# A change to a kernel

A Trainium2 kernel in raw Bass. Each change is traced through the code before it is run; then its result is given, and at the end why.

## The inputs

The reference program's inputs, by name, type and shape:

~~~text
x: float32 [64, 64, 256]
ctx_1024: float32 [64, 64, 128]
fside_BxSx2_0: float32 [64, 64, 2]
L0_attn_Wq: float32 [256, 256]
L0_attn_bq: float32 [256]
L0_attn_Wk: float32 [256, 256]
L0_attn_bk: float32 [256]
L0_attn_Wv: float32 [256, 256]
L0_attn_bv: float32 [256]
L0_attn_Wo: float32 [256, 256]
L0_attn_bo: float32 [256]
L0_xattn_Wq: float32 [256, 256]
L0_xattn_Wkv: float32 [128, 512]
L0_xattn_Wout: float32 [256, 256]
L0_xattn_bout: float32 [256]
L0_ffn_w_gate: float32 [1024, 256]
L0_ffn_w_up: float32 [1024, 256]
L0_ffn_w_down: float32 [256, 1024]
~~~

## The kernel

This version passes the check below. Parts that the changes do not touch are left out, as marked.

~~~python
from contextlib import ExitStack
import concourse.bass as bass
from concourse import mybir
F32 = mybir.dt.float32
F32R = mybir.dt.float32r
F16 = mybir.dt.float16
BF16 = mybir.dt.bfloat16
ALU = mybir.AluOpType
ACT = mybir.ActivationFunctionType
AX_X = mybir.AxisListType.X
P = 128
SEQ = 64
NSEQ = 64
E = 256
CTX = 128
HID = 1024
TOK = 256
NT = NSEQ * SEQ // TOK
BPT = TOK // SEQ
NG = 8
EC = E // P
VW = 64
LN_EPS = 1e-5
M_CLAMP = 60000.0
# ... lines 25 to 32 left out
        self.turn, self.parity = turn, parity
        self.n = turn * 2 + parity
    def back(self, k):
        m = self.parity - k
        return Tile(self.turn + m // 2 if m >= 0 else self.turn - (-m + 1) // 2, m % 2)
def there(t, tiles=NT):
    return not isinstance(t.n, int) or 0 <= t.n < tiles
def nth(t, per_tile, k):
    return t.n * per_tile + k
def dmas(t, count):
    return (t.turn + 1) * (16 * count)
def is_slot(s, n):
    return isinstance(s.n, int) and s.n == n
def waits_alone(eng):
    eng.nop(nofuse=True)
def run_slots(eng, slot, loop_from, last, tiles=NT, first=0):
# ... lines 49 to 53 left out
        for parity in range(2):
# ... lines 55 to 60 left out
class Weights:
    def __init__(self, nc, ctx, name, dram, scale):
        self.nc, self.name, self.dram, self.scale = nc, name, dram, scale
# ... lines 64 to 68 left out
        self.hi_done = ctx.enter_context(nc.semaphore(f"{name}_high"))
# ... lines 70 to 83 left out
    def split_high(self, act, p):
        n, k = self.pieces[p]
        act.wait_ge(self.loaded[n], 16)
        self.nc.scalar.activation(self.hi[n][:, k], self.raw[n][:, k], ACT.Copy,
                                  scale=self.scale.get(n, 1.0)).then_inc(self.hi_done, 1)
# ... lines 89 to 96 left out
class RotaryTables:
    ROWS = 4 * NT
    def __init__(self, nc, ctx, pos_dram, freq_dram, table):
        def sb(name, shape):
            return ctx.enter_context(nc.sbuf_tensor(f"r_{name}", shape, F32))
        self.nc, self.pos_dram, self.freq_dram = nc, pos_dram, freq_dram
        self.by_channel = table.rearrange("(a r) t k n -> r k a t n", r=2)
        self.pos, self.turns, self.cos, self.minus_sin = (
            sb(n, [self.ROWS, TOK]) for n in ("pos", "turns", "cos", "minus_sin"))
# ... lines 106 to 111 left out
    def angles(self, dve):
        nc, pos, turns, cos, step = self.nc, self.pos, self.turns, self.cos, self.step
        dve.wait_ge(self.loaded, 32)
        nc.vector.tensor_scalar(pos[:], pos[:], self.freq[:, 0:1], None, ALU.mult).then_inc(step, 1)
        dve.wait_ge(step, 1)
        nc.vector.tensor_scalar(turns[:], pos[:], INV_TWO_PI, ROUND, ALU.mult, ALU.add).then_inc(step, 1)
        dve.wait_ge(step, 2)
        nc.vector.tensor_scalar(turns[:], turns[:], ROUND, None, ALU.subtract).then_inc(step, 1)
        for k, part in enumerate(TWO_PI):
            dve.wait_ge(step, 3 + k)
            nc.vector.scalar_tensor_tensor(pos[:], turns[:], -part, pos[:], ALU.mult, ALU.add).then_inc(step, 1)
# ... lines 123 to 125 left out
        nc.vector.scalar_tensor_tensor(cos[:], pos[:], -1.0, pos[:], ALU.mult, ALU.max).then_inc(step, 1)
        dve.wait_ge(step, 8)
        nc.vector.tensor_scalar(cos[:], cos[:], -1.0, HALF_PI, ALU.mult, ALU.add).then_inc(step, 1)
# ... lines 129 to 132 left out
    def negative(self, dve):
        dve.wait_ge(self.sined, 2)
        self.nc.vector.tensor_scalar(self.minus_sin[:], self.pos[:], -1.0, None, ALU.mult).then_inc(self.step, 1)
# ... lines 136 to 141 left out
def attention(nc, heads, d_head, rope, src, kv_src, weights, x_out, consts, tables=None, ahead=()):
    G = heads // NG
    SPLIT = 3 * d_head * G
    CONST = 0 if rope else SELF_CONST
    ROWS_M = SPLIT + CONST
    ROWS_X = ROWS_M + 1
    NX = heads * SEQ // 512
    MCOL = NG * BPT * G // 2
    VS = 2 * (d_head + 1)
    OW = 28 if rope else VW
    KC = 1 if rope else EC
    pre = "x" if rope else "s"
    with ExitStack() as ctx:
        def sb(name, shape, dt):
            return ctx.enter_context(nc.sbuf_tensor(f"{pre}_{name}", shape, dt))
        def ps(name, shape):
            return ctx.enter_context(nc.psum_tensor(f"{pre}_{name}", shape, F32))
        def sem(name):
            return ctx.enter_context(nc.semaphore(f"{pre}_{name}"))
        wq, wk, wv, wo = (weights[n] for n in ("wq", "wk", "wv", "wo"))
        qin = None if rope else [sb(f"qin{i}", [P, EC, TOK], F32) for i in range(2)]
        kvin = [sb(f"kvin{i}", [P, KC, TOK], F32) for i in range(2)] if rope else None
        tok_in = [sb(f"tok{i}", [P, 2, E], F32) for i in range(2)]
        tok_a = [sb(f"toka{i}", [P, 2, E], F32) for i in range(2)] if rope else None
        kv_hi = [sb(f"kv_hi{i}", [P, KC, TOK], F32R) for i in range(2)]
        kv_lo = [sb(f"kv_lo{i}", [P, KC, TOK], F32R) for i in range(2)]
        q_hi = [sb("q_hi", [P, EC, TOK], F32R)] if rope else kv_hi
        q_lo = [sb("q_lo", [P, EC, TOK], F32R)] if rope else kv_lo
        qk16 = sb("qk16", [P, 2, 2, EC, TOK], F16)
        if rope:
            cs = [sb(f"cs{i}", [P, 2, TOK], F32) for i in range(2)]
            rot = sb("rot", [P, 2, 3, EC, TOK], F32)
        K3 = [sb(f"K3{i}", [ROWS_X, NG, TOK], F16) for i in range(2)]
        Qr = sb("Qr", [SPLIT, NG, TOK], F16)
        head_rows = sb("head_rows", [SPLIT, G], F32)
        Q3 = [sb(f"Q3{i}", [ROWS_X, NG, BPT, G * SEQ], F16) for i in range(2)]
        Vb = [sb(f"Vb{i}", [P, 2, heads * VS + VW], F32) for i in range(2)]
        PT = [sb(f"PT{i}", [P, heads * SEQ], F32) for i in range(2)]
        mx = sb("mx", [P, MCOL], F32)
        mT = sb("mT", [MCOL, P], F16)
        rec = sb("rec", [P, 2, heads // 2, 2], F32)
        On = sb("On", [P, 2, 2, E // 2], F32)
        aT_hi, aT_lo = sb("aT_hi", [P, 2, 2, P], F32R), sb("aT_lo", [P, 2, 2, P], F32R)
        y = sb("y", [P, 2, E], F32)
# ... lines 186 to 191 stand in the diff
        ident = sb("ident", [P, P], F32)
        if not rope:
            ident_bf = sb("identb", [P, P], BF16)
# ... lines 195 to 198 left out
            bqk = sb("bqk", [P, 2, EC], F32)
        psX = [ps(f"psX{i}", [P, 512]) for i in range(2)]
        psM = [ps(f"psM{i}", [P, 512]) for i in range(2)]
        psJ = [ps(f"psJ{i}", [P, 512]) for i in range(2)]
# ... lines 203 to 205 left out
        s_cs = [sem(f"cos_sin_loaded{i}") for i in range(2)]
# ... lines 207 to 210 left out
        s_split = sem("inputs_split")
        s_qkproj = sem("qk_projected")
        s_hi = sem("qk_high")
        s_lo = sem("qk_low")
        s_vproj = sem("v_projected")
        s_vb = sem("v_placed")
# ... lines 217 to 223 stand in the diff
        s_mt = sem("maxima_copied")
        s_mrow = [sem(f"shift_rows{i}") for i in range(2)]
        s_xscore = sem("scores")
        s_exp = sem("probs")
        s_pv = sem("pv_done")
        s_rec = sem("sums_inverted")
        s_on = sem("normalised")
        s_atr = sem("attn_transposed")
        s_ahi = sem("attn_high")
        s_alo = sem("attn_low")
        s_proj = sem("out_projected")
        s_xb = sem("residual_biased")
        s_y = sem("residual_added")
        s_stat = sem("stats_done")
# ... lines 238 to 243 stand in the diff
            s_xtr = sem("input_transposed")
            s_xhi = sem("input_high")
            s_xlo = sem("input_low")
# ... lines 247 to 253 stand in the diff
        hi_per = 2 if rope else 4
        STEPS = 2 * NX
        i_chunk = [slice(SEQ * b, SEQ * (b + 1)) for b in range(BPT)]
        const_loads = [(bo_bc[:], consts["bo"]), (ident[:], consts["ident"]), (head_rows[:], consts["head_rows"])]
        if not rope:
            const_loads += [(mask_raw[:, 0], consts["mask_q"]), (mask_raw[:, 1], consts["mask_k"]), (bv_bc[:], consts["bv"]), (bqk[:], consts["bqk"])]
        for i in range(2):
            const_loads += [(K3[i][SPLIT:ROWS_X, :, :], consts["k_rows"])]
            if not rope:
                const_loads += [(Q3[i][SPLIT:ROWS_M], consts["q_rows"])]
        def aT_ps():
            return psJ[0][:, 0:2 * P].rearrange("p (b r q) -> p b r q", b=2, r=2)
        def po(pr):
            return psO[:, pr, 0:OW * heads // 2].rearrange("p (h w) -> p h w", w=OW)[:, :, 0:2 * (d_head + 1)].rearrange(
                "p h (b e) -> p h b e", e=d_head + 1)
        def cs_of(n):
            return consts["cs"][n].rearrange("(o c) m -> o c m", o=1).to_broadcast([P // 8, 8, 2 * TOK])
        def ahead_pieces(s):
            k = s.n - (NT - 2) if isinstance(s.n, int) and not rope else -1
            return ahead[1].share(k, 5) if k >= 0 else ()
# ... lines 274 to 279 stand in the diff
            if not rope:
                weights.load(sp)
            def slot(s):
                e, f, c, d = s.back(-1), s.back(-2), s.back(2), s.back(3)
                i = s.parity
                if there(f):
                    if there(s):
                        sp.wait_ge(s_split, nth(s, 2, 2))
                        if rope:
                            waits_alone(sp)
                            sp.wait_ge(s_xtr, nth(s, 1, 1))
                        waits_alone(sp)
                    if rope:
                        sp.dma_start(kvin[i][:], kv_src[:, :, bass.ds(f.n * TOK, TOK)]).then_inc(s_in[i], 16)
                        sp.dma_start(tok_a[i][:], src["tok"][f.n]).then_inc(s_in[i], 16)
                    else:
                        sp.dma_start(qin[i][:], src["T"][:, :, bass.ds(f.n * TOK, TOK)]).then_inc(s_in[i], 16)
                if rope and there(e):
# ... lines 298 to 305 stand in the diff
                        sp.wait_ge(s_y, nth(c.back(2), 2, 2))
                        waits_alone(sp)
                    sp.dma_start(tok_in[i][:], src["tok"][c.n]).then_inc(s_tok[i], 16)
                if there(s):
                    if there(c):
                        sp.wait_ge(s_k3[i], dmas(c, 3))
                        waits_alone(sp)
                    for o in range(2):
                        sp.wait_ge(s_hi, nth(s, hi_per, hi_per // 2 * (o + 1)))
                        sp.wait_ge(s_lo, nth(s, hi_per, hi_per // 2 * (o + 1)))
# ... lines 316 to 326 stand in the diff
                if not rope and is_slot(s, 0):
                    tables.load(sp)
                if not rope and is_slot(s, 1):
# ... lines 330 to 333 left out
                if there(d):
                    sp.wait_ge(s_new, nth(d, 2, 2))
                    waits_alone(sp)
                    sp.dma_start(x_out[d.n], x_new[1 - i][:]).then_inc(s_store[1 - i], 16)
            run_slots(sp, slot, 4, NT + 2, first=-2)
            for i in range(2):
                sp.wait_ge(s_store[i], 16 * NT // 2)
# ... lines 341 to 343 left out
        def _(pool):
# ... lines 345 to 348 left out
            if not rope:
                pool.wait_ge(s_const, 16 * len(const_loads))
                nc.gpsimd.tensor_scalar(bqk[:, 0], bqk[:, 0], d_head ** -0.5, None, ALU.mult).then_inc(s_bq, 1)
                pool.wait_ge(s_bq, 1)
            for i in range(2):
                for b in range(2):
                    nc.gpsimd.memset(v_of(i, slice(b * SEQ, (b + 1) * SEQ), b)[:, :, :, d_head:d_head + 1],
# ... lines 356 to 358 left out
            def by_cos(s, o):
                pool.wait_ge(s_plain, nth(s, 2, o + 1))
                if o == 0:
                    pool.wait_ge(s_cs[s.parity], dmas(s, 1))
                if there(s.back(1)):
                    pool.wait_ge(s_rot, nth(s.back(1), 2, o + 1))
                nc.gpsimd.tensor_tensor(rot[:, o, 2], rot[:, o, 0],
                                        cs[s.parity][:, 0:1, :].to_broadcast([P, EC, TOK]), ALU.mult).then_inc(s_cos, 1)
            def low_parts(s, o):
                pool.wait_ge(s_rot, nth(s, 2, o + 1))
                pool.wait_ge(s_hi, nth(s, 2, o + 1))
                if there(s.back(1)):
                    pool.wait_ge(s_scr[o], s.n * 16)
                nc.gpsimd.tensor_tensor(qk16[:, o, 1], rot[:, o, 1], qk16[:, o, 0], ALU.subtract).then_inc(s_lo, 1)
            def split_input(s):
                i = s.parity
                pool.wait_ge(s_in[i], dmas(s, n_in))
                if there(s.back(2)):
                    pool.wait_ge(s_vproj, nth(s.back(2), 1, 1))
                waits_alone(pool)
                raw = kvin[i] if rope else qin[i]
                nc.gpsimd.tensor_copy(kv_hi[i][:], raw[:]).then_inc(s_split, 1)
                pool.wait_ge(s_split, nth(s, 2, 1))
                nc.gpsimd.tensor_tensor(kv_lo[i][:], raw[:], kv_hi[i][:].bitcast(F32), ALU.subtract).then_inc(s_split, 1)
            def add_out_bias(c):
                i = c.parity
                pool.wait_ge(s_tok[i], dmas(c, 1))
# ... lines 386 to 392 stand in the diff
                pool.wait_ge(s_eps, nth(c, 2, pr + 1))
# ... lines 394 to 420 stand in the diff
        @block.scalar
        def _(act):
            for dst, dram in const_loads:
# ... lines 424 to 430 left out
            def high_parts(s, o):
                if there(s.back(1)):
                    act.wait_ge(s_scr[o], (s.n) * 16)
                if rope:
                    act.wait_ge(s_rot, nth(s, 2, o + 1))
                    nc.scalar.activation(qk16[:, o, 0], rot[:, o, 1], ACT.Copy).then_inc(s_hi, 1)
                    return
                act.wait_ge(s_qkproj, nth(s, 2, o + 1))
                for ch in range(EC):
                    nc.scalar.activation(qk16[:, o, 0, ch], psJ[o][:, bass.ts(ch, TOK)], ACT.Identity,
                                         bias=bqk[:, o, ch:ch + 1]).then_inc(s_hi, 1)
            def plain(s, o):
                act.wait_ge(s_qkproj, nth(s, 2, o + 1))
                if there(s.back(1)):
                    act.wait_ge(s_swap, nth(s.back(1), 2, o + 1))
                    act.wait_ge(s_cos, nth(s.back(1), 2, o + 1))
                nc.scalar.activation(rot[:, o, 0], psJ[o][:].rearrange("p (c n) -> p c n", c=EC), ACT.Copy,
                                     scale=1.0 if o else d_head ** -0.5).then_inc(s_plain, 1)
            def probs(c, k):
                pr, x = divmod(k, NX)
                act.wait_ge(s_xscore, nth(c, STEPS, k + 1))
                if there(c.back(1)):
                    act.wait_ge(s_pv, nth(c.back(1), 2, pr + 1))
                nc.scalar.activation(PT[pr][:, bass.ts(x, 512)], psX[k % 2][:], ACT.Exp).then_inc(s_exp, 1)
            def attn_high(c, pr):
                act.wait_ge(s_atr, nth(c, 2, pr + 1))
                if there(c.back(1)):
# ... lines 458 to 463 stand in the diff
                    act.wait_ge(s_qkproj, nth(e.back(1), 2, 1))
                nc.scalar.activation(q_hi[0][:], psJ[1][:].rearrange("p (c n) -> p c n", c=EC),
                                     ACT.Copy).then_inc(s_xhi, 1)
            def place_v(s):
                act.wait_ge(s_vproj, nth(s, 1, 1))
                for b in range(2):
                    rows = slice(b * SEQ, (b + 1) * SEQ)
                    nc.scalar.activation(v_of(s.parity, rows, b)[:, :, :, 0:d_head],
                                         psJ[1][rows, :].rearrange("p (r h e) -> p r h e", r=2, e=d_head),
                                         ACT.Copy).then_inc(s_vb, 1)
# ... lines 474 to 503 stand in the diff
                    ahead[1].split_high(act, p)
            run_slots(act, slot, 4, NT + 2, first=-1)
            if not rope:
# ... lines 507 to 509 left out
        def _(dve):
# ... lines 511 to 513 left out
            dve.wait_ge(s_const, 16 * len(const_loads))
            dve.wait_ge(s_init, 7)
            if not rope:
# ... lines 517 to 551 stand in the diff
                dve.wait_ge(s_mscore, nth(b_, STEPS, m + 1))
                if m == 0 and there(b_.back(1)):
                    dve.wait_ge(s_mtr, nth(b_.back(1), 1, 1))
                nc.vector.tensor_reduce(mx[:, bass.ts(m, 8)], psM[m % 2][:].rearrange("p (c k) -> p c k", k=SEQ),
                                        AX_X, ALU.max).then_inc(s_mx, 1)
            def normalise(c, pr):
                dve.wait_ge(s_pv, nth(c, 2, pr + 1))
# ... lines 559 to 564 left out
                nc.vector.tensor_tensor(
                    On[:, pr].rearrange("p b (h e) -> p b h e", e=d_head),
                    o[:, :, :, 0:d_head].rearrange("p h b e -> p b h e"),
                    rec[:, pr].rearrange("p h (b e) -> p b h e", e=1).to_broadcast([P, 2, heads // 2, d_head]),
                    ALU.mult).then_inc(s_on, 1)
            def attn_low(c, pr):
                dve.wait_ge(s_ahi, nth(c, 2, pr + 1))
                nc.vector.tensor_tensor(aT_lo[:, pr].rearrange("p r (b q) -> p b r q", b=2), aT_ps(),
                                        aT_hi[:, pr].bitcast(F32).rearrange("p r (b q) -> p b r q", b=2),
                                        ALU.subtract).then_inc(s_alo, 1)
            def place_v(s):
                dve.wait_ge(s_vproj, nth(s, 1, 1))
                for b in range(2):
                    rows = slice(b * SEQ, (b + 1) * SEQ)
                    out = v_of(s.parity, rows, b)[:, :, :, 0:d_head]
                    v = psJ[1][rows, :].rearrange("p (r h e) -> p r h e", r=2, e=d_head)
                    bias = bv_bc[rows, :].rearrange("p (r h e) -> p r h e", r=1, e=d_head)
                    nc.vector.tensor_tensor(out, v, bias.to_broadcast([SEQ, 2, heads, d_head]),
                                            ALU.add).then_inc(s_vb, 1)
            def residual(c, pr):
                dve.wait_ge(s_proj, nth(c, 2, pr + 1))
                dve.wait_ge(s_xb, nth(c, 1, 1))
                if there(c.back(1)):
                    dve.wait_ge(s_new, nth(c.back(1), 2, pr + 1))
                nc.vector.tensor_tensor(y[:, pr], psJ[0][:, 0:E], tok_in[c.parity][:, pr], ALU.add).then_inc(s_y, 1)
                dve.wait_ge(s_y, nth(c, 2, pr + 1))
                nc.vector.bn_stats(stats[:, pr], y[:, pr]).then_inc(s_stat, 1)
                dve.wait_ge(s_stat, nth(c, 2, pr + 1))
                waits_alone(dve)
                nc.vector.bn_aggr(mv[:, pr], stats[:, pr]).then_inc(s_var, 1)
            def input_low(e):
                dve.wait_ge(s_xhi, nth(e, 1, 1))
                nc.vector.tensor_tensor(q_lo[0][:], psJ[1][:].rearrange("p (c n) -> p c n", c=EC),
                                        q_hi[0][:].bitcast(F32), ALU.subtract).then_inc(s_xlo, 1)
            def shifts(b_):
# ... lines 600 to 642 stand in the diff
                    tables.angles(dve)
                    tables.negative(dve)
            run_slots(dve, slot, 4, NT + 2, first=-1)
# ... lines 646 to 649 left out
        def _(pe):
# ... lines 651 to 655 left out
            def qk_copied(s, o):
                if rope:
                    pe.wait_ge(s_plain, nth(s, 2, o + 1))
                else:
                    pe.wait_ge(s_lo, nth(s, 4, 2 * o + 2))
            def project(s, o):
                w, hi, lo = (wk, kv_hi, kv_lo) if o else (wq, q_hi, q_lo)
                x_hi, x_lo = (hi[s.parity], lo[s.parity]) if o or not rope else (hi[0], lo[0])
                n_k = KC if o else EC
                for ch in range(EC):
                    for k in range(n_k):
                        last = mm3(nc, psJ[o][:, bass.ts(ch, TOK)], w[0][:, k, bass.ts(ch, P)],
                                   w[1][:, k, bass.ts(ch, P)], x_hi[:, k], x_lo[:, k], k == 0, k == n_k - 1)
                last.then_inc(s_qkproj, 1)
            def max_scores(b_, m):
                if m or there(b_.back(1)):
# ... lines 672 to 678 stand in the diff
                    nc.tensor.matmul(out[:], ident_bf[:], mask_q[:], start=True, stop=True, skip_group_check=True)
                for k in range(8):
                    g, b, a = (m * 8 + k) // (BPT * G // 2), (m * 8 + k) // (G // 2) % BPT, k % (G // 2)
                    last = nc.tensor.matmul(out[:, bass.ts(k, SEQ)], Q3[i][0:ROWS_M, g, b, bass.ts(a, P)],
                                            K3[i][0:ROWS_M, g, i_chunk[b]], start=rope and k == 0, stop=True,
                                            skip_group_check=True)
                last.then_inc(s_mscore, 1)
            def scores(c, k):
                pr, x = divmod(k, NX)
                i, out = c.parity, psX[k % 2]
                if k > 1 or there(c.back(1)):
                    pe.wait_ge(s_exp, nth(c, STEPS, k - 1))
                if k == 0:
                    pe.wait_ge(s_mrow[i], dmas(c, 1))
                if not rope:
                    nc.tensor.matmul(out[:], ident_bf[:], mask_k[:], start=True, stop=True, skip_group_check=True)
                n_g = 8 // G
                for b in range(2):
                    for n in range(n_g):
                        g, b4 = x * n_g + n, 2 * pr + b
                        last = nc.tensor.matmul(out[b * SEQ:(b + 1) * SEQ, bass.ts(n, G * SEQ)],
# ... lines 700 to 717 stand in the diff
                    last = nc.tensor.transpose(psJ[0][:, bass.ts(b, P)], On[:, pr, b], ident[:])
                last.then_inc(s_atr, 1)
            def project_out(c, pr):
                pe.wait_ge(s_alo, nth(c, 2, pr + 1))
                for r in range(2):
                    last = mm3(nc, psJ[0][:, 0:E], aT_hi[:, pr, r], aT_lo[:, pr, r], wo[0][:, r], wo[1][:, r],
                               r == 0, r == 1)
                last.then_inc(s_proj, 1)
            def transpose_input(e):
                pe.wait_ge(s_in[e.parity], dmas(e, n_in))
                if there(e.back(2)):
                    pe.wait_ge(s_vb, nth(e.back(2), 2, 2))
                elif there(e.back(1)):
                    qk_copied(e.back(1), 1)
                for r in range(2):
                    for ch in range(EC):
                        last = nc.tensor.transpose(psJ[1][:, ch * TOK + r * P:ch * TOK + (r + 1) * P],
                                                   tok_a[e.parity][:, r, bass.ts(ch, P)], ident[:])
                last.then_inc(s_xtr, 1)
            def project_v(s):
                for pr in range(2):
                    for k in range(KC):
                        x = bass.ts(pr, P)
                        last = mm3(nc, psJ[1][:, bass.ts(pr, E)], kv_hi[s.parity][:, k, x], kv_lo[s.parity][:, k, x],
                                   wv[0][:, k], wv[1][:, k], k == 0, k == KC - 1)
                last.then_inc(s_vproj, 1)
# ... lines 744 to 750 stand in the diff
                    if rope:
# ... lines 752 to 776 stand in the diff
                    if there(c):
# ... lines 778 to 793 stand in the diff
                            pe.wait_ge(s_y, nth(d, 2, 2))
                        elif there(s):
                            qk_copied(s, 0)
                        transpose_attn(c, 0)
                    if there(c):
# ... lines 799 to 816 stand in the diff
    N = FT * P
    NTF = NSEQ * SEQ // N
    HC = HID // P
    with ExitStack() as ctx:
        def sb(name, shape, dt):
            return ctx.enter_context(nc.sbuf_tensor(f"f_{name}", shape, dt))
        def ps(name, shape):
            return ctx.enter_context(nc.psum_tensor(f"f_{name}", shape, F32))
        def sem(name):
            return ctx.enter_context(nc.semaphore(f"f_{name}"))
# ... lines 827 to 829 left out
        x_hi = [sb(f"x_hi{i}", [P, EC, N], F32R) for i in range(2)]
        x_lo = [sb(f"x_lo{i}", [P, EC, N], F32R) for i in range(2)]
# ... lines 832 to 837 left out
        mv = sb("mv", [P, FT, 2], F32)
        rstd = sb("rstd", [P, FT], F32)
        x_new = [sb(f"xn{i}", [P, FT, E], F32) for i in range(2)]
        minus_half = sb("mh", [P, FT], F32)
        ident = sb("ident", [P, P], F32)
# ... lines 843 to 851 left out
        s_xhi = sem("input_high")
        s_xlo = sem("input_low")
# ... lines 854 to 860 left out
        s_y = sem("residual_added")
# ... lines 862 to 865 left out
        s_new = sem("normed")
        s_store = [sem(f"out_stored{i}") for i in range(2)]
# ... lines 868 to 871 left out
        def _(sp):
            sp.dma_start(ident[:], consts["ident"]).then_inc(s_const, 16)
            def slot(s):
                e, f, c, i = s.back(-1), s.back(-2), s.back(1), s.parity
                if is_tile(f):
                    if is_tile(s):
                        sp.wait_ge(s_xtr, nth(s, 1, 1))
                        waits_alone(sp)
                    sp.dma_start(x_tok[i][:].rearrange("p (a r) e -> p a r e", a=2), x_in[f.n])\
                        .then_inc(s_in[i], 16)
                if is_tile(s):
                    if is_tile(s.back(2)):
                        sp.wait_ge(s_y, nth(s.back(2), 2, 2))
                        waits_alone(sp)
                    sp.dma_start(x_res[i][:].rearrange("p (a r) e -> p a r e", a=2), x_in[s.n])\
                        .then_inc(s_res[i], 16)
                if is_tile(c):
                    for half in range(2):
                        rows = slice(2 * half, 2 * half + 2)
                        sp.wait_ge(s_new, nth(c, FT, 2 * half + 2))
                        waits_alone(sp)
                        sp.dma_start(out[c.n][:, rows], x_new[1 - i][:, rows]).then_inc(s_store[1 - i], 16)
            run_slots(sp, slot, 2, NTF, NTF, first=-2)
            for i in range(2):
                sp.wait_ge(s_store[i], 32 * NTF // 2)
        @block.scalar
        def _(act):
            def input_high(e):
                for ch in range(EC):
                    act.wait_ge(s_xtr, nth(e, 1, 1))
                    if is_tile(e.back(2)):
                        act.wait_ge(s_up, nth(e.back(2), HC, HC))
                    nc.scalar.activation(x_hi[e.parity][:, ch], psT[ch][:], ACT.Copy).then_inc(s_xhi, 1)
# ... lines 905 to 924 left out
        def _(dve):
            def input_low(e):
                for ch in range(EC):
                    dve.wait_ge(s_xhi, nth(e, EC, ch + 1))
                    nc.vector.tensor_tensor(x_lo[e.parity][:, ch], psT[ch][:], x_hi[e.parity][:, ch].bitcast(F32),
                                            ALU.subtract).then_inc(s_xlo, 1)
# ... lines 931 to 961 left out
        def _(pool):
            nc.gpsimd.memset(minus_half[:], -0.5).then_inc(s_init, 1)
            pool.wait_ge(s_init, 1)
            def slot(s):
                c = s.back(1)
                for h in range(HC):
# ... lines 968 to 971 left out
                    if is_tile(c) and h in (5, 7):
                        half = h // 7
                        rows = slice(2 * half, 2 * half + 2)
# ... lines 975 to 990 left out
        def _(pe):
            pe.wait_ge(s_const, 16)
            pe.wait_ge(weights.lo_done, len(weights.pieces))
            def transpose_input(e):
                pe.wait_ge(s_in[e.parity], dmas(e, 1))
                if is_tile(e.back(1)):
                    pe.wait_ge(s_xlo, nth(e.back(1), EC, EC))
                for ch in range(EC):
                    for r in range(FT):
                        last = nc.tensor.transpose(psT[ch][:, bass.ts(r, P)], x_tok[e.parity][:, r, bass.ts(ch, P)],
                                                   ident[:])
                last.then_inc(s_xtr, 1)
            def slot(s):
# ... lines 1004 to 1008 left out
                for h in range(HC):
                    if is_tile(s):
# ... lines 1011 to 1013 left out
                        for w, bank, done in ((wg, psG[h % 2], s_gate), (wu, psU[h % 2], s_up)):
                            for k in range(EC):
                                last = mm3(nc, bank[:], w[0][:, k, bass.ts(h, P)], w[1][:, k, bass.ts(h, P)],
# ... lines 1017 to 1020 left out
                    if is_tile(c) and h % 2:
# ... lines 1022 to 1026 left out
                        for k in range(HC):
                            x = bass.ts(r, P)
                            last = mm3(nc, psD[r // 2][:, r % 2], h_hi[c.parity][:, k, x], h_lo[c.parity][:, k, x],
# ... lines 1030 to 1040 left out
    def weights(ctx, pre, names, scale={}):
# ... lines 1042 to 1068 left out
def layout(inputs):
# ... lines 1070 to 1072 left out
    def rows(b):
# ... lines 1074 to 1082 left out
    def head_rows(d):
# ... lines 1084 to 1134 left out
~~~

## The check

Each version is built for the chip and then run in the instruction-level simulator with its race detector on. The run must end, and the outputs must be finite and agree with the reference within bounds. A version can fail by a data race, a semaphore race, a deadlock, NaN or inf, wrong values, a read of memory that it has not written, or a refusal by the build. The simulator fills memory that was never written with NaN and refuses most reads of bytes that still belong to an earlier tile. The race detector takes semaphore waits and drains, with what follows from them, as order. Queue order serves between TensorE's matmuls and transposes, except in the row-tile case below; on another engine it does not order a compute instruction's write after an earlier compute instruction's read, whatever the distance. It also counts as data races, when nothing orders them, two engines on one PSUM bank and 32-partition quadrant, reads included; two matmuls from different row tiles of one tiling mode into one bank and quadrant; and two Pool instructions in which different Q7 cores both read or both write the same 16 partitions, the cores being counted from each operand's start partition. A wait on an engine's compute instruction covers its earlier compute instructions. Most reads of SBUF or PSUM bytes last written under another tensor's name are refused, padding included.

## Change 1, to the kernel above

~~~diff
--- before.py
+++ after.py
@@ -186,6 +186,7 @@
         stats = sb("stats", [P, 2, 6], F32)
         mv = sb("mv", [P, 2, 2], F32)
         rstd = sb("rstd", [P, 2], F32)
+        shift = sb("shift", [P, 2], F32)
         x_new = [sb(f"xn{i}", [P, 2, E], F32) for i in range(2)]
         bo_bc = sb("bo", [P, E], F32)
         minus_half = sb("mh", [P, 1], F32)
@@ -217,7 +218,7 @@
         s_scr = [sem(f"{n}_parts_stored") for n in "qk"]
         s_qr = sem("q_rows_loaded")
         s_k3 = [sem(f"k_rows_loaded{i}") for i in range(2)]
-        s_q3 = sem("q_spread")
+        s_q3 = [sem(f"q_spread_{n}") for n in ("act", "dve")]
         s_mscore = sem("max_scores")
         s_mx = sem("maxima")
         s_mtr = sem("maxima_transposed")
@@ -238,6 +239,7 @@
         s_var = sem("variance_done")
         s_eps = sem("eps_added")
         s_rstd = sem("rstd_done")
+        s_shift = sem("norm_shift_done")
         s_new = sem("normed")
         s_store = [sem(f"out_stored{i}") for i in range(2)]
         if rope:
@@ -247,7 +249,7 @@
             s_plain = sem("rot_plain")
             s_swap = sem("rot_swapped")
             s_cos = sem("rot_by_cos")
-            s_sin = sem("rot_by_sin")
+            s_sin = [sem(f"{n}_by_sin") for n in "qk"]
             s_rot = sem("rotated")
         scratch = consts["scratch"]
         n_in = 2 if rope else 1
@@ -274,6 +276,25 @@
         def v_of(i, rows, b):
             return Vb[i][rows, :, 0:heads * VS].rearrange("p r (h w) -> p r h w", w=VS)[
                 :, :, :, b * (d_head + 1):(b + 1) * (d_head + 1)]
+        def by_sin(eng, unit, s, o):
+            eng.wait_ge(s_swap, nth(s, 2, o + 1))
+            eng.wait_ge(s_cs[s.parity], dmas(s, 1))
+            unit.tensor_tensor(rot[:, o, 1], rot[:, o, 1], cs[s.parity][:, 1:2, :].to_broadcast([P, EC, TOK]),
+                               ALU.mult).then_inc(s_sin[o], 1)
+        spreads = range(1), range(1, G)
+        def spread_q(eng, compute, s, who):
+            i = s.parity
+            eng.wait_ge(s_qr, nth(s, 48, 48))
+            if there(s.back(2)):
+                eng.wait_ge(s_xscore, nth(s.back(2), STEPS, STEPS))
+            for h in spreads[who]:
+                compute(Q3[i][0:SPLIT, :, :, bass.ts(h, SEQ)].rearrange("r g b q -> r (g b) q"),
+                        Qr[:].rearrange("r g (b q) -> r (g b) q", q=SEQ), head_rows[:, h:h + 1])\
+                    .then_inc(s_q3[who], 1)
+        def wait_spread(eng, s):
+            for done, heads_of in zip(s_q3, spreads):
+                eng.wait_ge(done, nth(s, len(heads_of), len(heads_of)))
+                waits_alone(eng)
         block = ctx.enter_context(nc.Block())
         @block.sync
         def _(sp):
@@ -298,8 +319,9 @@
                     if there(s.back(1)):
                         sp.wait_ge(s_cos, nth(s.back(1), 2, 2))
                         waits_alone(sp)
-                        sp.wait_ge(s_sin, nth(s.back(1), 2, 2))
-                        waits_alone(sp)
+                        for o in range(2):
+                            sp.wait_ge(s_sin[o], nth(s.back(1), 1, 1))
+                            waits_alone(sp)
                     sp.dma_start(cs[1 - i][:], cs_of(e.n)).then_inc(s_cs[1 - i], 16)
                 if there(c):
                     if there(c.back(2)):
@@ -316,11 +338,12 @@
                         sp.dma_start(scratch[i, o].rearrange("r g a n -> g r (a n)"),
                                      qk16[:, o].rearrange("p a c n -> p (a c n)")).then_inc(s_scr[o], 16)
                         sp.wait_ge(s_scr[o], (s.n + 1) * 16)
+                        waits_alone(sp)
                         if there(c):
                             if o:
                                 sp.wait_ge(s_xscore, nth(c, STEPS, STEPS))
                             else:
-                                sp.wait_ge(s_q3, nth(s.back(1), G, G))
+                                wait_spread(sp, s.back(1))
                         for k, part in enumerate(((0, 1, 0), (0, 0, 1))[o]):
                             to = (Qr, K3[i])[o][bass.ts(k, E // NG)].rearrange("r g n -> r (g n)")
                             sp.dma_start(to, scratch[i, o, :, :, part]).then_inc((s_qr, s_k3[i])[o], 16)
@@ -386,7 +409,7 @@
                 nc.gpsimd.tensor_tensor(tok_in[i][:], tok_in[i][:],
                                         bo_bc[:].rearrange("p (o n) -> p o n", o=1).to_broadcast([P, 2, E]),
                                         ALU.add).then_inc(s_xb, 1)
-            def layer_norm(c, pr):
+            def norm_factors(c, pr):
                 pool.wait_ge(s_var, nth(c, 2, pr + 1))
                 waits_alone(pool)
                 nc.gpsimd.tensor_scalar(rstd[:, pr:pr + 1], mv[:, pr, 1:2], LN_EPS, None, ALU.add).then_inc(s_eps, 1)
@@ -394,27 +417,25 @@
                 nc.gpsimd.tensor_tensor(rstd[:, pr:pr + 1], rstd[:, pr:pr + 1], minus_half[:],
                                         ALU.pow).then_inc(s_rstd, 1)
                 pool.wait_ge(s_rstd, nth(c, 2, pr + 1))
-                if pr == 0 and there(c.back(2)):
-                    pool.wait_ge(s_store[c.parity], dmas(c.back(2), 1))
                 waits_alone(pool)
-                nc.gpsimd.tensor_scalar(x_new[c.parity][:, pr], y[:, pr], mv[:, pr, 0:1], rstd[:, pr:pr + 1],
-                                        ALU.subtract, ALU.mult).then_inc(s_new, 1)
+                nc.gpsimd.tensor_scalar(shift[:, pr:pr + 1], mv[:, pr, 0:1], rstd[:, pr:pr + 1], -1.0,
+                                        ALU.mult, ALU.mult).then_inc(s_shift, 1)
             def slot(s):
                 e, c, d = s.back(-1), s.back(2), s.back(3)
                 if rope and there(s):
                     by_cos(s, 0)
                     by_cos(s, 1)
                     low_parts(s, 0)
+                    by_sin(pool, nc.gpsimd, s, 1)
+                    low_parts(s, 1)
+                if there(d):
+                    norm_factors(d, 1)
                 if there(c):
                     add_out_bias(c)
-                if there(d):
-                    layer_norm(d, 1)
-                if rope and there(s):
-                    low_parts(s, 1)
                 if there(e):
                     split_input(e)
                 if there(c):
-                    layer_norm(c, 0)
+                    norm_factors(c, 0)
                 for p in ahead_pieces(s):
                     ahead[1].split_low(pool, nc.gpsimd, p)
             run_slots(pool, slot, 6, NT + 2, first=-1)
@@ -458,6 +479,14 @@
                     act.wait_ge(s_proj, nth(c.back(1), 2, pr + 1))
                 nc.scalar.activation(aT_hi[:, pr].rearrange("p r (b q) -> p b r q", b=2), aT_ps(),
                                      ACT.Copy).then_inc(s_ahi, 1)
+            def normed(c, pr):
+                act.wait_ge(s_shift, nth(c, 2, pr + 1))
+                if pr == 0 and there(c.back(2)):
+                    act.wait_ge(s_store[c.parity], dmas(c.back(2), 1))
+                nc.scalar.activation(x_new[c.parity][:, pr], y[:, pr], ACT.Identity, bias=shift[:, pr:pr + 1],
+                                     scale=rstd[:, pr:pr + 1]).then_inc(s_new, 1)
+            def by_rows(out, rows, factor):
+                return nc.scalar.activation(out, rows, ACT.Copy, scale=factor)
             def input_high(e):
                 act.wait_ge(s_xtr, nth(e, 1, 1))
                 if there(e.back(1)):
@@ -474,30 +503,37 @@
             def slot(s):
                 e, b_, c, d = s.back(-1), s.back(1), s.back(2), s.back(3)
                 if there(s):
-                    plain(s, 0) if rope else high_parts(s, 0)
+                    for o in range(2):
+                        plain(s, o) if rope else high_parts(s, o)
                 for k in range(NX):
                     if there(c):
                         probs(c, k)
-                    if k == 0 and there(s):
-                        plain(s, 1) if rope else high_parts(s, 1)
                     if k == 1 and there(s) and rope:
                         high_parts(s, 0)
                     if k == NX - 2 and there(d):
                         attn_high(d, 1)
-                if rope and there(b_):
-                    place_v(b_)
+                if there(d):
+                    normed(d, 0)
                 if rope and there(s):
                     high_parts(s, 1)
                 for k in range(NX, STEPS):
                     if there(c):
                         probs(c, k)
-                        if k == NX + NX // 2 - 1:
-                            attn_high(c, 0)
-                if rope and there(e):
-                    input_high(e)
+                    if k == NX:
+                        if rope and there(b_):
+                            place_v(b_)
+                    if there(c) and k == NX + NX // 2 - 1:
+                        attn_high(c, 0)
+                    if k == NX + NX // 2 - 1:
+                        if there(d):
+                            normed(d, 1)
+                    if k == STEPS - 2 and rope and there(e):
+                        input_high(e)
                 if there(b_):
                     act.wait_ge(s_mt, nth(b_, 1, 1))
                     act.dma_start(Q3[b_.parity][ROWS_M:ROWS_X], mT[:]).then_inc(s_mrow[b_.parity], 16)
+                if there(s):
+                    spread_q(act, by_rows, s, 0)
                 if not rope and is_slot(s, 1):
                     tables.sines(act)
                 for p in ahead_pieces(s):
@@ -517,35 +553,23 @@
                 nc.vector.tensor_copy(mask_q[:], mask_raw[:, 0]).then_inc(s_mask, 1)
                 nc.vector.tensor_copy(mask_k[:], mask_raw[:, 1]).then_inc(s_mask, 1)
                 nc.vector.tensor_copy(ident_bf[:], ident[:]).then_inc(s_mask, 1)
-            def spread_q(s):
-                i = s.parity
-                dve.wait_ge(s_qr, nth(s, 48, 48))
-                if there(s.back(2)):
-                    dve.wait_ge(s_xscore, nth(s.back(2), STEPS, STEPS))
-                for h in range(G):
-                    nc.vector.tensor_scalar(Q3[i][0:SPLIT, :, :, bass.ts(h, SEQ)].rearrange("r g b q -> r (g b) q"),
-                                            Qr[:].rearrange("r g (b q) -> r (g b) q", q=SEQ), head_rows[:, h:h + 1],
-                                            None, ALU.mult).then_inc(s_q3, 1)
+            def by_rows(out, rows, factor):
+                return nc.vector.tensor_scalar(out, rows, factor, None, ALU.mult)
             def low_parts(s, o):
                 dve.wait_ge(s_hi, nth(s, 4, 2 * o + 2))
                 for ch in range(EC):
                     nc.vector.scalar_tensor_tensor(qk16[:, o, 1, ch], psJ[o][:, bass.ts(ch, TOK)],
                                                    bqk[:, o, ch:ch + 1], qk16[:, o, 0, ch],
                                                    ALU.add, ALU.subtract).then_inc(s_lo, 1)
-            def swapped_by_sin(s, o):
+            def swapped(s, o):
                 dve.wait_ge(s_plain, nth(s, 2, o + 1))
                 if there(s.back(1)):
                     dve.wait_ge(s_lo, nth(s.back(1), 2, o + 1))
                     dve.wait_ge(s_hi, nth(s.back(1), 2, o + 1))
                 waits_alone(dve)
                 nc.vector.stream_shuffle(rot[:, o, 1], rot[:, o, 0], [n ^ 1 for n in range(32)]).then_inc(s_swap, 1)
-                dve.wait_ge(s_swap, nth(s, 2, o + 1))
-                if o == 0:
-                    dve.wait_ge(s_cs[s.parity], dmas(s, 1))
-                nc.vector.tensor_tensor(rot[:, o, 1], rot[:, o, 1],
-                                        cs[s.parity][:, 1:2, :].to_broadcast([P, EC, TOK]), ALU.mult).then_inc(s_sin, 1)
             def rotated(s, o):
-                dve.wait_ge(s_sin, nth(s, 2, o + 1))
+                dve.wait_ge(s_sin[o], nth(s, 1, 1))
                 dve.wait_ge(s_cos, nth(s, 2, o + 1))
                 nc.vector.tensor_tensor(rot[:, o, 1], rot[:, o, 1], rot[:, o, 2], ALU.add).then_inc(s_rot, 1)
             def maxima(b_, m):
@@ -600,43 +624,48 @@
                 dve.wait_ge(s_mtr, nth(b_, 1, 1))
                 if there(b_.back(1)):
                     dve.wait_ge(s_mrow[1 - b_.parity], dmas(b_.back(1), 1))
-                nc.vector.tensor_scalar(mT[:], psJ[0][0:MCOL, 0:P], M_CLAMP, -M_CLAMP,
+                nc.vector.tensor_scalar(mT[:], psJ[1][0:MCOL, 0:P], M_CLAMP, -M_CLAMP,
                                         ALU.min, ALU.max).then_inc(s_mt, 1)
             def slot(s):
                 e, b_, c, d = s.back(-1), s.back(1), s.back(2), s.back(3)
-                if there(s) and not rope:
-                    low_parts(s, 0)
+                if there(s):
+                    if rope:
+                        swapped(s, 0)
+                        by_sin(dve, nc.vector, s, 0)
+                    else:
+                        low_parts(s, 0)
+                        low_parts(s, 1)
                 for k in range(NX):
-                    if k == 1 and there(s):
-                        rotated(s, 0) if rope else low_parts(s, 1)
+                    if k == 1 and there(s) and rope:
+                        rotated(s, 0)
                     if k == NX - 1 and there(d):
                         attn_low(d, 1)
                     if there(b_):
                         maxima(b_, k)
-                    if k == 0 and there(s) and rope:
-                        swapped_by_sin(s, 0)
+                    if k == 1 and there(s) and rope:
+                        swapped(s, 1)
+                if rope and there(s):
+                    rotated(s, 1)
                 if there(d):
                     residual(d, 1)
-                if rope and there(s):
-                    swapped_by_sin(s, 1)
-                    rotated(s, 1)
-                if not rope and there(b_):
-                    place_v(b_)
                 if there(c):
                     normalise(c, 0)
                 for k in range(NX, STEPS):
                     if there(b_):
                         maxima(b_, k)
+                    if k == NX:
+                        if not rope and there(b_):
+                            place_v(b_)
+                    if k == STEPS - 2 and rope and there(e):
+                        input_low(e)
                     if k == NX + NX // 2 - 1 and there(c):
                         attn_low(c, 0)
+                if there(b_):
+                    shifts(b_)
                 if there(c):
                     residual(c, 0)
-                if there(b_):
-                    shifts(b_)
-                if rope and there(e):
-                    input_low(e)
                 if there(s):
-                    spread_q(s)
+                    spread_q(dve, by_rows, s, 1)
                 if there(c):
                     normalise(c, 1)
                 if not rope and is_slot(s, 1):
@@ -672,7 +701,7 @@
                     if not (m == 1 and not there(b_.back(1))):
                         pe.wait_ge(s_mx, nth(b_, STEPS, m - 1))
                 if m == 0:
-                    pe.wait_ge(s_q3, nth(b_, G, G))
+                    wait_spread(pe, b_)
                     pe.wait_ge(s_k3[b_.parity], dmas(b_, 3))
                 out, i = psM[m % 2], b_.parity
                 if not rope:
@@ -700,18 +729,20 @@
                                                 K3[i][0:ROWS_X, g, i_chunk[b4]], Q3[i][0:ROWS_X, g, b4],
                                                 start=rope and n == 0, stop=True, skip_group_check=True)
                 last.then_inc(s_xscore, 1)
-            def attend(c, pr):
-                if there(c.back(1)):
-                    pe.wait_ge(s_on, nth(c.back(1), 2, pr + 1))
-                pe.wait_ge(s_vb, nth(c, 2, 2))
-                for h in range(heads):
-                    if h % 8 == 0:
-                        pe.wait_ge(s_exp, nth(c, STEPS, pr * NX + h // 8 + 1))
+            def attend(c, k):
+                pr, x = divmod(k, NX)
+                if x == 0:
+                    pe.wait_ge(s_vb, nth(c, 2, 2))
+                    if there(c.back(1)):
+                        pe.wait_ge(s_on, nth(c.back(1), 2, pr + 1))
+                pe.wait_ge(s_exp, nth(c, STEPS, k + 1))
+                for h in range(8 * x, 8 * x + 8):
                     col = h // 2 * OW
                     last = nc.tensor.matmul(psO[(h % 2) * SEQ:(h % 2 + 1) * SEQ, pr, col:col + VW],
                                             PT[pr][:, bass.ts(h, SEQ)], Vb[c.parity][:, pr, h * VS:h * VS + VW],
                                             start=True, stop=True, skip_group_check=True)
-                last.then_inc(s_pv, 1)
+                if x == NX - 1:
+                    last.then_inc(s_pv, 1)
             def transpose_attn(c, pr):
                 pe.wait_ge(s_on, nth(c, 2, pr + 1))
                 for b in range(2):
@@ -744,7 +775,7 @@
             def transpose_maxima(b_):
                 pe.wait_ge(s_mx, nth(b_, STEPS, STEPS))
                 waits_alone(pe)
-                nc.tensor.transpose(psJ[0][0:MCOL, 0:P], mx[:], ident[:]).then_inc(s_mtr, 1)
+                nc.tensor.transpose(psJ[1][0:MCOL, 0:P], mx[:], ident[:]).then_inc(s_mtr, 1)
             def slot(s):
                 e, b_, c, d = s.back(-1), s.back(1), s.back(2), s.back(3)
                 if there(s):
@@ -752,25 +783,22 @@
                         pe.wait_ge(s_xlo, nth(s, 1, 1))
                     else:
                         pe.wait_ge(s_split, nth(s, 2, 2))
+                    if there(d):
+                        pe.wait_ge(s_y, nth(d, 2, 1))
+                    elif there(b_):
+                        qk_copied(b_, 0)
+                    project(s, 0)
+                    if rope:
+                        pe.wait_ge(s_split, nth(s, 2, 2))
                     if there(c):
                         pe.wait_ge(s_mt, nth(c, 1, 1))
                     elif there(b_):
-                        qk_copied(b_, 0)
-                    project(s, 0)
+                        qk_copied(b_, 1)
+                    project(s, 1)
                 for k in range(NX):
-                    if k == 1 and there(s):
-                        if rope:
-                            pe.wait_ge(s_split, nth(s, 2, 2))
-                        elif there(c):
-                            pe.wait_ge(s_vb, nth(c, 2, 2))
-                        elif there(b_):
-                            qk_copied(b_, 1)
-                        project(s, 1)
                     if k == NX - 1 and there(d):
                         if there(s):
                             qk_copied(s, 0)
-                        elif there(c):
-                            pe.wait_ge(s_mt, nth(c, 1, 1))
                         else:
                             pe.wait_ge(s_y, nth(d, 2, 1))
                         transpose_attn(d, 1)
@@ -778,16 +806,18 @@
                         scores(c, k)
                     if there(b_):
                         max_scores(b_, k)
+                    if there(c) and k:
+                        attend(c, k - 1)
                 if there(d):
                     project_out(d, 1)
+                if there(c):
+                    attend(c, NX - 1)
                 if there(b_):
                     if there(s):
                         qk_copied(s, 1)
                     elif there(c):
-                        pe.wait_ge(s_vb, nth(c, 2, 2))
+                        pe.wait_ge(s_mt, nth(c, 1, 1))
                     project_v(b_)
-                if there(c):
-                    attend(c, 0)
                 for k in range(NX, STEPS):
                     if k == NX + NX // 2 and there(c):
                         if there(d):
@@ -799,18 +829,19 @@
                         scores(c, k)
                     if there(b_):
                         max_scores(b_, k)
+                    if there(c) and k > NX:
+                        attend(c, k - 1)
+                    if k == STEPS - 2 and rope and there(e):
+                        transpose_input(e)
+                if there(b_):
+                    if rope and there(e):
+                        pe.wait_ge(s_xlo, nth(e, 1, 1))
+                    else:
+                        pe.wait_ge(s_vb, nth(b_, 2, 2))
+                    transpose_maxima(b_)
                 if there(c):
                     project_out(c, 0)
-                if rope and there(e):
-                    transpose_input(e)
-                if there(b_):
-                    if there(c):
-                        pe.wait_ge(s_y, nth(c, 2, 1))
-                    elif there(s):
-                        qk_copied(s, 0)
-                    transpose_maxima(b_)
-                if there(c):
-                    attend(c, 1)
+                    attend(c, STEPS - 1)
             run_slots(pe, slot, 4, NT + 2, first=-1)
 def ffn(nc, x_in, weights, out, consts):
     FT = 4
~~~

### Trace

1. The hunks, in order.
 - New SBUF tile `shift` [P,2]. `s_q3` and `s_sin` become pairs; `s_shift` is new.
 - `by_sin` becomes shared: o=0 on DVE, o=1 on Pool. `spread_q` is shared: head 0 on ACT, heads 1..G-1 on DVE. `wait_spread` is added.
 - SP: the `s_sin` waits are per o, there is a lone nop after the `s_scr` wait, and `wait_spread` guards Qr.
 - Pool: `layer_norm` becomes `norm_factors`, ending in `shift`; the slot is reordered.
 - ACT: `normed` writes x_new; the order of `plain`, `high_parts`, `place_v` and `input_high` changes.
 - DVE: `swapped` loses its multiply, `shifts` reads psJ[1], the slot is reordered.
 - PE: `attend` goes eight heads at a time, maxima are transposed into psJ[1], and the psJ waits change.

2. Sizes. The line `psO[:, pr, 0:OW * heads // 2]` with two column widths and E=256 fits heads=32, d_head=8, G=4, NX=4, STEPS=8 for rope, and heads=16, d_head=16, G=2, NX=2, STEPS=4 for self. SPLIT is 96 in both. `shift` adds 8 bytes a partition, so space needs no sum.

3. psJ[0]. Writers in a slot are project(s,0), transpose_attn(d,1), project_out(d,1), transpose_attn(c,0), project_out(c,0). Can project(s,0) overwrite unread output? At s=5, d=2: `pe.wait_ge(s_y, nth(d, 2, 1))` is 5, reached by residual(2,0) in slot 4, the bank's last reader. At s=1 and 2, d is absent and `qk_copied(b_, 0)` covers the only earlier use. In slot NT, transpose_attn(d,1) takes the `s_y` branch. Every later writer waits for s_alo, s_y or the copied projection. The bank is ordered.

4. psJ[1]. The slot order is project(s,1), project_v(b_), transpose_input(e), transpose_maxima(b_). project waits `s_mt` of c, whose maxima were transposed in slot s-1. At s=1 there is no c; qk_copied(0,1) and s_xlo(1) cover plain and the input split. project_v waits qk_copied(s,1), or `s_mt` of c at s=NT. transpose_input waits `s_vb` of e.back(2), which is b_. transpose_maxima waits `s_xlo` of e, which follows s_xhi and hence s_vb; without e it waits s_vb directly. Is an ACT read of this bank able to meet a DVE read? input_low follows s_xhi, and shifts follows the PE transpose, itself after both. No overlap remains.

5. Rotation. rot[:,1,1] is written by swapped (DVE), by_sin (Pool), rotated (DVE). Pool waits s_swap = 2(s+1) and s_cs; rotated waits `s_sin[o]` = s+1 and s_cos. Each of the pair has one incrementing engine. The next swapped(s+1,1) waits s_lo and s_hi of s. cs[1-i] is reloaded after s_cos and both s_sin counts of s-1. All Pool operands of the rotation begin at partition 0, so the cores agree on partitions.

6. Query spread. ACT adds 1 per tile, DVE G-1 (3 or 1), and `nth(s, len(heads_of), len(heads_of))` matches. The column slices of Q3 are disjoint. Does ACT read head_rows before it is loaded? Its wait on s_qr follows SP loads that follow s_lo; in self, DVE made s_lo after `dve.wait_ge(s_const...)`; in rope the chain passes through s_rot, also from DVE. Reuse of Q3[i] waits s_xscore of s-2, and from s=2 on the Qr reload waits both spread counts. The ACT scale is an fp32 [96,1] pointer, and the Trainium skill's page ScalarE: Activation LUTs allows per-partition scale and bias.

7. Normalisation. shift = -mean·rstd, then Identity gives y·rstd + shift, the same value as before. `act.wait_ge(s_shift, ...)` covers rstd, written earlier on Pool, and y through s_var. Can rstd or shift be rewritten while ACT still reads? norm_factors(c,pr) waits s_var, from residual(c,pr), which waits `s_new` of the tile before; ACT makes s_new. mv and stats take the same chain. The store guard moved into normed for pr=0, and pr=1 follows it on ACT. s_shift runs (0,0),(0,1),(1,0), monotone, with slot order d,1 then c,0.

8. attend. For rope, each 64-column write spills over the next heads' 28 columns, so heads must ascend. Chunks x=0..3 keep h at 0..31; the last column is 15·28+64=484, within 512. The s_on wait at x=0 protects the bank from the old normalise; s_vb is awaited at x=0 of both halves; s_exp count k+1 covers each PT chunk. s_pv comes with x=NX-1 only. The rec write in normalise is still behind s_on through s_pv. Vb[b_.parity] is refilled after s_vproj, a PE increment later than attend(d, STEPS-1).

9. Deadlock, rope, a middle slot. PE projects both, so ACT's two `plain` calls finish. DVE: swapped 0, by_sin 0, maxima 0, rotated 0, maxima 1, swapped 1. Pool: both by_cos, low 0 after ACT's k=1 high part, by_sin 1. At k=2 PE needs exp 1 and maxima 0 for its scores; nothing there waits on later work. DVE's attn_low(d,1) at k=3 needs attn_high at ACT k=2 and PE's transpose at k=3. project_out(d,1) then permits residual(d,1), then Pool's norm_factors(d,1), then ACT's normed(d,1) at k=5. Pool first needs high_parts(s,1), which ACT issues before k=4. At k=6 PE transposes the input after attend(c,5); ACT handles it after probs 6; DVE after maxima 6. PE at k=7 needs only exp 6 by count (probs 5) and maxima 5. The end waits for s_mx=STEPS and s_xlo, both free.

10. Deadlock, self and the edges. low_parts 0 and 1 need both projections, waiting only on slot s-1. DVE place_v at k=2 needs project_v, issued before k=2; attn_low(c,0) there needs the PE transpose at k=3, which precedes scores 3. shifts precedes residual(c,0), and PE transposes maxima before project_out(c,0), in the same order. In slot -1 the input transpose stands outside `there(c)`, so it runs. In slot NT+2, of the tiles' work only d's remains, with its counts already reachable. SP's xscore wait sits after the Qr loads that ACT's spread needs, so no ring forms.

11. Weighing. The riskiest new access is transposed maxima sharing psJ[1] with the input split and value projection; `pe.wait_ge(s_xlo, nth(e, 1, 1))` or the s_vb branch closes its entry, and the s_mt wait its exit. Hidden lines, such as the rest of normalise, leave some doubt. No failure was reached, so the forecast is a pass.

Verdict before the run: it passes the check (chance of passing: 83 in 100).

### Result

The version passed the check.

## Why change 1 passed

A near version was refused by the build:

~~~text
ValueError: I-433: Engine Pool is invalid for TensorScalarPtr instruction. Must be DVE. A scalar_tensor_tensor runs only on the Vector engine (DVE), and the compiler refuses the program. Use nc.vector.scalar_tensor_tensor
  line 52, in run_slots: peeled(range(first, loop_from))
  line 51, in peeled: slot(Tile(s // 2, s % 2))
  line 437, in slot: norm_factors(c, 0)
  line 420, in norm_factors: nc.gpsimd.scalar_tensor_tensor(shift[:, pr:pr + 1], mv[:, pr, 0:1], -1.0, rstd[:, pr:pr + 1],
~~~

From that version to this one:

~~~diff
--- before.py
+++ after.py
@@ -295,4 +295,5 @@
             for done, heads_of in zip(s_q3, spreads):
                 eng.wait_ge(done, nth(s, len(heads_of), len(heads_of)))
+                waits_alone(eng)
         block = ctx.enter_context(nc.Block())
         @block.sync
@@ -338,4 +339,5 @@
                                      qk16[:, o].rearrange("p a c n -> p (a c n)")).then_inc(s_scr[o], 16)
                         sp.wait_ge(s_scr[o], (s.n + 1) * 16)
+                        waits_alone(sp)
                         if there(c):
                             if o:
@@ -343,5 +345,4 @@
                             else:
                                 wait_spread(sp, s.back(1))
-                                waits_alone(sp)
                         for k, part in enumerate(((0, 1, 0), (0, 0, 1))[o]):
                             to = (Qr, K3[i])[o][bass.ts(k, E // NG)].rearrange("r g n -> r (g n)")
@@ -418,6 +419,6 @@
                 pool.wait_ge(s_rstd, nth(c, 2, pr + 1))
                 waits_alone(pool)
-                nc.gpsimd.scalar_tensor_tensor(shift[:, pr:pr + 1], mv[:, pr, 0:1], -1.0, rstd[:, pr:pr + 1],
-                                               ALU.mult, ALU.mult).then_inc(s_shift, 1)
+                nc.gpsimd.tensor_scalar(shift[:, pr:pr + 1], mv[:, pr, 0:1], rstd[:, pr:pr + 1], -1.0,
+                                        ALU.mult, ALU.mult).then_inc(s_shift, 1)
             def slot(s):
                 e, c, d = s.back(-1), s.back(2), s.back(3)
~~~

The easiest place to break was the new Pool step that turns mean and rstd into `shift`. This version computes it with `nc.gpsimd.tensor_scalar(shift[:, pr:pr + 1], mv[:, pr, 0:1], rstd[:, pr:pr + 1], -1.0, ALU.mult, ALU.mult)`: one tensor, a [P,1] scalar and a constant.

The near version differed there by `nc.gpsimd.scalar_tensor_tensor`, with `rstd` as a second tensor. The build refused it: "Engine Pool is invalid for TensorScalarPtr instruction. Must be DVE", raised from `norm_factors(c, 0)`. That rule comes from the message. The replacement form was already in use: the removed `layer_norm` called Pool `tensor_scalar` with two [P,1] scalars in the passing kernel. Both forms give minus mean times rstd. The diff also moves one `waits_alone` into `wait_spread` and adds one after the `s_scr` wait; the near version was refused before any run, so what their absence would have done is not shown.

The rest holds in the printed code. `s_shift` orders the Pool writes of `rstd` and `shift` before ACT's `normed`. Their rewrite follows `s_var`, whose residual waits `s_new` of the tile before. The shared psJ[1] is guarded by `pe.wait_ge(s_xlo, nth(e, 1, 1))` or the `s_vb` branch on entry and by `s_mt` on exit.

On a chip. No chip run of this version is shown, and a pass in the simulator leaves that open.

The trace in hindsight. The ordering steps on psJ[1] and normalisation, 4 and 7, close the main races, but no step asked whether Pool accepts the new `shift` instruction, which is where the near version failed. Step 7 checked its value and order only.

Step 9 is false in "PE at k=7 needs only exp 6 by count (probs 5) and maxima 5". That holds for `scores` and `max_scores`; at k=7 `attend(c, 6)` also waits s_exp for count 7, that is probs 6. It is harmless, since scores 6 is issued earlier and ACT runs probs 6 before `input_high`.

Step 8's remark on the `rec` write rested partly on left-out lines of `normalise`, as step 11 admits. The pass settles that doubt for the simulator.

To carry over. When a change adds a small per-partition computation on Pool, check the instruction form itself as well as its ordering: here the build takes `tensor_scalar` with a [P,1] scalar on Pool and refuses `scalar_tensor_tensor`.
